# A change to a kernel

A Trainium2 kernel in raw Bass. Each change is traced through the code before it is run; then its result is given, and at the end why.

## The inputs

From the reference program:

~~~python
kernel_name = 'mk_conv_preact_d4_conv_nchw64_2818c5'
~~~

The reference program's inputs, by name, type and shape:

~~~text
x: float32 [8, 64, 96, 96]
L0_conv_W_qkv: float32 [384, 64]
L0_conv_W_out: float32 [64, 128]
L0_conv_b_out: float32 [64]
L0_conv_gamma: float32 [64]
L0_conv_beta: float32 [64]
L1_conv_W_off: float32 [128, 64, 3, 3]
L1_conv_W_conv: float32 [64, 64, 3, 3]
L1_conv_b_conv: float32 [64]
L2_conv_weight: float32 [64, 64, 3, 3]
L2_conv_bias: float32 [64]
L3_conv_weight: float32 [64, 64, 3, 3]
L3_conv_bias: float32 [64]
L3_conv_cm_weight: float32 [27, 72, 3, 3]
L3_conv_cm_bias: float32 [27]
~~~

## The kernel

This version passes the check below. Parts that the changes do not touch are left out, as marked.

~~~python
from contextlib import ExitStack
import concourse.bass as bass
from concourse import mybir
ALU = mybir.AluOpType
ACT = mybir.ActivationFunctionType
AX = mybir.AxisListType
F32 = mybir.dt.float32
I32 = mybir.dt.int32
C = 64
HW = 96
TOK = HW * HW
PAD1 = HW + 2
PAD2 = HW + 4
CHUNK = 1024
NCHUNK = TOK // CHUNK
TILES = TOK // 128
ROWS = 4
RT = HW // ROWS
PAIRS = RT // 2
RN = ROWS * HW
KK = 9
R = 2
DROWS = 8
DN = DROWS * HW
STEP_W = HW + 2 * R - 1
GROUPS = TILES // 2
STEPS = 4
GN = 256
NG = 2
META = 4 * (KK + 4 * KK)
TAB_W = HW + 3
TAB_H = HW + 2
TAB = TAB_H * TAB_W
DIRECTIONS = ((0, 1), (1, -1), (1, 0), (1, 1))
PLANE = 20 * 512
CUT = 80
PIECES = PAD2 * PAD2 // CUT
PARTS = 4
CREDIT = 8
EPS = 1e-5
G_NORM = NCHUNK
G_TAPS = (G_NORM + 1, G_NORM + 1 + 6)
G_CONV = (G_TAPS[1] + 6, G_TAPS[1] + 10)
G_COSINES = G_CONV[1] + 4
G_OFFSETS = G_COSINES + 2
assert G_OFFSETS + PARTS == GROUPS
PLACES = {0: ((), (), (), (), (), ()),
          1: (((0, 0),), (), ((0, 1),), ((0, 2),), ((0, 3),), ((0, None),))}
PART_ORDER = (2, 1, 3, 0)
CONV_PLACES = ((0,), (1, 2), (3, None))
SUM_PLACES = ((0,), (), (), (1,), (), (), (2,), (), (3,), (), (), (None,))
COSINE_PLACES = ((), (0,), (), (), (1,), (), (), (2,), (), (3,), (), (None,))
OFFSET_PLACES = ((0, 1), (2,), (3,))
FAR_BITS = 0x40000000
assert R == 2
class Chain:
    def __init__(self, engine, sem):
        self.engine, self.sem, self.count, self.before = engine, sem, 0, None
    def after(self):
        if self.before is not None:
            self.engine.wait_ge(*self.before)
            self.before = None
        return self.engine
    def own(self, instruction):
        instruction.then_inc(self.sem, 1)
        self.count += 1
        self.before = (self.sem, self.count)
        return self.before
    def named(self, instruction, sem, value):
        instruction.then_inc(sem, 1)
        self.before = (sem, value)
        return self.before
    def at(self, earlier):
        self.engine.wait_ge(*earlier)
        return self.engine
    def restart(self):
        if self.before is not None:
            self.after()
            self.engine.sem_inc(self.sem, 1)
        if self.count:
            self.engine.sem_clear(self.sem)
        self.count = 0
def build(nc, x, Wqkv, Wout, b_out, gamma, beta, Woff, Wconv, b_conv, W2, b2, W3, b3, Wcm, bcm, out):
    NB = x.shape[0]
    NP = NB // 2
    xin = x.rearrange("b c h w -> (b c) (h w)")
    xout = out.rearrange("b c h w -> (b c) (h w)")
    with ExitStack() as ctx:
        def sb(name, shape, dt=F32):
            return ctx.enter_context(nc.sbuf_tensor(name, shape, dt))
        def dram(name, shape):
            return nc.dram_tensor(name, shape, F32, kind="Internal").ap()
        def sem(name):
            s = ctx.enter_context(nc.semaphore(name))
            sems.append(s)
            return s
# ... lines 97 to 105 left out
        T = sb("work", [128, 12 * DN + (DROWS + 2 * R) * STEP_W])
# ... lines 107 to 117 left out
        w2 = sb("w2", [96, 128])
# ... lines 119 to 126 left out
        by = sb("by", [128, TILES, KK])
# ... lines 128 to 137 left out
        zero = sb("zero", [128, 512])
        taps = sb("taps", [128, 2 * R + 2])
# ... lines 140 to 142 left out
        metas = sb("metas", [128, 2, META])
        G = sb("gathered_corners", [128, NG, KK, 4 * C])
        V = sb("sampled", [128, 2, KK * C])
        W = sb("weighted_corners", [128, 4, KK * C])
        VT = sb("sampled_by_channel", [128, 2, 5, GN])
        res = sb("res", [128, GN])
        ob = sb("ob", [128, GN])
        ps = ctx.enter_context(nc.psum_tensor("ps", [128, 8, 512], F32))
# ... lines 151 to 156 left out
        m_mm, m_cp, t1_mm, t1_cp, at_mm, at_cp, y_mm, y_cp = map(sem, (
            "m_mm", "m_cp", "t1_mm", "t1_cp", "at_mm", "at_cp", "y_mm", "y_cp"))
        y_scaled, x1_ready, x1_stored, xn1_ready = map(sem, ("y_scaled", "x1_ready", "x1_stored", "xn1_ready"))
        off_mm, off_read, clipped, parts_x, hats_y, hat_used, u_max, max_tr, deformed = map(sem, (
            "off_mm", "off_read", "clipped", "parts_x", "hats_y", "hat_used", "u_max", "max_tr", "deformed"))
        x1_back, conv_mm, conv_added = map(sem, ("x1_back", "conv_mm", "conv_added"))
        xn2_ready, c2_sum, c2_copied, c2_mm, c2_added = map(sem, ("xn2_ready", "c2_sum", "c2_copied", "c2_mm", "c2_added"))
        x3_stored, xn3_ready = sem("x3_stored"), sem("xn3_ready")
        n_copied, n_squared, n_tr, tab_cp, borders, cst_zeroed = map(sem, (
# ... lines 166 to 174 left out
        meta_loaded = (sem("meta_loaded0"), sem("meta_loaded1"))
        gathered = [sem(f"gathered{i}") for i in range(NG)]
        gather_may_start = sem("gather_may_start")
        weighted, transposed, vt_copied, proj_done, group_added, res_loaded, out_stored = map(sem, (
            "weighted", "transposed", "vt_copied", "proj_done", "group_added", "res_loaded", "out_stored"))
        x_flat1, x_flat2 = R1[:, 0:TOK], R2[:, 0:TOK]
        pad2_1 = R1[:, :].rearrange("p (h w) -> p h w", w=PAD2)
# ... lines 182 to 184 left out
        eq = T[:, 3 * CHUNK:5 * CHUNK]
        eqT = T[:, 5 * CHUNK:7 * CHUNK]
        u_, v_ = T[:, 0:DN], T[:, DN:2 * DN]
        cx = T[:, 2 * DN:6 * DN].rearrange("p (b n) -> p b n", b=4)
        hy = T[:, 6 * DN:8 * DN].rearrange("p (b n) -> p b n", b=2)
        inner, prod, prod2, prod3 = (T[:, q * DN:(q + 1) * DN] for q in range(8, 12))
        steps_x = T[:, 12 * DN:].rearrange("p (h w) -> p h w", w=STEP_W)
        omT = T[:, 0:TILES * 54].rearrange("p (t j) -> p t j", j=54)
        cst_n, cst_0 = (2 * ROWS + 2) * PAD2, TILES * 54
# ... lines 194 to 200 left out
        M = TILES // PARTS * 2 * KK
        coordinate_slots = [R1[:, q * M:(q + 1) * M] for q in range(7)]
        meta_all = R1[:, 7 * M:7 * M + GROUPS * META]
        norm2 = T[0:PIECES, 8000 + 8 * CUT:8000 + 18 * CUT]
        def rows(v):
            return v.rearrange("p (h w) -> p h w", w=HW)
        def setup():
# ... lines 208 to 249 left out
            with nc.Block() as block:
                @block.sync
                def _(sp):
                    for dst, src in loads:
                        sp.dma_start(dst, src).then_inc(setup_dma, 16)
                    sp.wait_ge(setup_v, 1)
                    for dst, src in stores:
                        sp.dma_start(dst, src).then_inc(setup_a, 16)
                    sp.wait_ge(setup_a, 16 * len(stores))
                @block.gpsimd
                def _(pool):
                    chain = Chain(pool, setup_pool)
                    def band(m, size, value, width=128):
                        chain.own(chain.after().memset(m, value))
                        v = m.rearrange("p (g d) -> p g d", d=size)
                        chain.own(chain.after().affine_select(out=v, in_=v, pattern=[[-size, width // size], [0, size]],
                                                              compare_op=ALU.is_ge, fill=0.0, base=0, channel_multiplier=1))
                        chain.own(chain.after().affine_select(out=v, in_=v, pattern=[[size, width // size], [0, size]],
                                                              compare_op=ALU.is_ge, fill=0.0, base=size - 1, channel_multiplier=-1))
# ... lines 269 to 283 left out
                POOL_OPS = 4 * 3 + 6
# ... lines 285 to 380 left out
                def _(sp):
                    for s in sems:
                        sp.sem_clear(s)
        def cosine_weights():
            pieces = []
            for dx in range(3):
                for i in range(2):
                    for dy in range(3):
                        pieces.append((wcs[dx * 8 + i * 4:dx * 8 + i * 4 + 4, dy, 27 * i:27 * i + 27],
                                       Wcm[:, C + 4:C + 8, dy, dx].rearrange("o c -> c o")))
                        for k in range(4):
                            r = 24 + k * 6 + dx * 2 + i
                            pieces.append((wcs[r:r + 1, dy, 27 * i:27 * i + 27],
                                           Wcm[:, C + 3 - k:C + 4 - k, dy, dx].rearrange("o c -> c o")))
            return pieces
        def program(block, p, prepare, sample):
# ... lines 397 to 415 left out
            def conv_rhs(view, border, r, dy, dx, count=ROWS):
                return view[:, bass.ds(r + (border + dy), count), border + dx:border + dx + HW]
            @block.sync
            def _(sp):
                def load_meta(g, slot):
                    sp.dma_start(metas[:, slot, :], meta_before[:, bass.ds(g * META, META)]).then_inc(meta_loaded[slot], 16)
                def load_res(g):
                    sp.dma_start(res[:, :], x3_before[:, bass.ds(g * GN, GN)]).then_inc(res_loaded, 16)
                def store_out(g):
                    sp.wait_ge(group_added, g + 2)
                    sp.dma_start(out_before[:, bass.ds(g * GN, GN)], ob[:, :]).then_inc(out_stored, 16)
                def group(g, e, last=False):
                    load_res(g)
                    if not last:
                        sp.wait_ge(weighted, g * STEPS + CREDIT)
                        load_meta(g + 1, 1 - e)
                    store_out(g)
# ... lines 433 to 450 left out
                def put_tile(t, e):
                    sp.wait_ge(cos_cp, t + 3)
                    for i in range(3):
                        planes = dotd[4 * i:4 * i + 4] if i < 2 else dotd[8:10]
                        of = cs[e][i:128:32] if i < 2 else cs[e][2:4]
                        sp.dma_start(planes[:, bass.ds(t * ROWS + 2, ROWS), 2:2 + HW], rows(of)).then_inc(cos_put[e], 16)
                    sp.wait_ge(tab_cp, t + 1)
                    for i in range(2):
                        src = tabst[:, e, i].rearrange("p r c -> p (r c)")
                        src = bass.AP(src.tensor, src.offset, [list(src.ap[0]), [C, ROWS], [1, 2 * C]])
                        dst = tabp[i, bass.ds(t * ROWS, ROWS), 1:1 + HW, :].rearrange("h w c -> w h c")
                        sp.dma_start(dst, src).then_inc(tab_put[e], 16)
# ... lines 463 to 477 left out
                for k, (sy, sx) in enumerate(DIRECTIONS):
                    shifted = sy * PAD2 + sx
                    sp.dma_start(norm2[:, 2 * CUT:].rearrange("p (i k f) -> p i k f", i=2, f=CUT)[:, :, k, :],
                                 piece(dots_dram[8:10, shifted:shifted + PAD2 * PAD2])).then_inc(dots_loaded, 16)
                sp.dma_start(dots.rearrange("p (k f) -> p k f", f=CUT), piece(dots_dram[0:8, 0:PAD2 * PAD2])).then_inc(dots_loaded, 16)
                sp.wait_ge(tab_cp, RT + 1)
                sp.dma_start(tabp[:, HW:HW + 1, 1:1 + HW, :].rearrange("i h w c -> w i (h c)"),
# ... lines 485 to 489 left out
                def load_cosines(q, e):
                    sp.wait_ge(om_mm, q + 1)
                    r0 = q * (2 * ROWS)
                    run = cst[e][0:24].rearrange("p h w -> p (h w)").shape[1]
                    src = cos_dram[:, bass.ds((r0 + 1) * PAD2 + 1, run)]
                    sp.dma_start(cst[e][0:24].rearrange("p h w -> p (h w)"),
                                 bass.AP(src.tensor, src.offset, [[1, 3], [PAD2 * PAD2, 8], [1, run]])).then_inc(cs_loaded[e], 16)
                    for k, (sy, sx) in enumerate(DIRECTIONS):
                        row = 24 + k * 6
                        src = cos_dram[k:k + 1, bass.ds((r0 + 1 - sy) * PAD2 + (1 - sx), run)]
                        sp.dma_start(cst[e][row:row + 6].rearrange("p h w -> p (h w)"),
                                     bass.AP(src.tensor, src.offset, [[1, 3], [4 * PAD2 * PAD2, 2], [1, run]])).then_inc(cs_loaded[e], 16)
                for h in range(PARTS):
                    g = G_OFFSETS + h
                    for u in range(PAIRS // PARTS):
                        q = h * (PAIRS // PARTS) + u
                        load_cosines(q, q % 2)
                        if sample and u == 0:
# ... lines 508 to 510 left out
                            if g + 1 < GROUPS:
                                sp.wait_ge(weighted, g * STEPS + CREDIT)
                                load_meta(g + 1, (g + 1) % 2)
                if sample:
# ... lines 515 to 525 left out
            def _(pool):
                if not sample:
                    return
                with pool.Fori(0, GROUPS // 2) as j:
                    for e in range(2):
                        idx = metas[:, e, 0:STEPS * KK].bitcast(I32)
                        pool.wait_ge(meta_loaded[e], j * 16 + 16)
                        for s in range(STEPS):
                            pool.wait_ge(weighted, j * (2 * STEPS) + (e * STEPS + s + 1 - NG + CREDIT))
                            pool.sem_inc(gather_may_start, 1)
                            for k in range(KK):
                                pool.indirect_dma_start(
                                    out=G[:, s % NG, k, :], out_offset=None, in_=table,
                                    in_offset=bass.IndirectOffsetOnAxis(ap=idx[:, s * KK + k:s * KK + k + 1], axis=0),
                                ).then_inc(gathered[s % NG], 16)
            @block.vector
            def _(v):
                ch = Chain(v, dve_own)
                def group_norm(q, tiles, eps, affine=False):
# ... lines 545 to 560 left out
                    ch.after()
                    v.nop().then_inc(gn_ready, 1)
                def normalize_lower(out, in_, ready):
                    ch.own(ch.after().tensor_scalar(out[:, HW // 2:, :], in_[:, HW // 2:, :], scale, shift, ALU.mult, ALU.add))
                    ch.after()
                    v.nop().then_inc(ready, 1)
                def zero_border(view, border, side):
                    ch.own(ch.after().memset(view[:, 0:border, :], 0.0))
                    ch.own(ch.after().memset(view[:, side - border:side, :], 0.0))
                    ch.own(ch.after().memset(view[:, border:side - border, 0:border], 0.0))
                    ch.own(ch.after().memset(view[:, border:side - border, side - border:side], 0.0))
                def weigh(g, slot, s, sum_on_pe):
                    b = s % NG
                    v.wait_ge(gathered[b], g * (KK * 16 * STEPS // NG) + KK * 16 * (s // NG + 1))
                    Gs = G[:, b].rearrange("p k (q c) -> p (k q) c", c=C)
                    Gq = G[:, b].rearrange("p k (q c) -> p q k c", c=C)
                    w = metas[:, slot, STEPS * KK + s * 4 * KK:STEPS * KK + (s + 1) * 4 * KK] if isinstance(slot, int) else \
                        metas[:].rearrange("p e m -> p (e m)")[:, bass.ds(slot * META + (STEPS * KK + s * 4 * KK), 4 * KK)]
                    if sum_on_pe:
                        v.wait_ge(transposed, g * STEPS + (s + 2))
                        w4 = w.rearrange("p (k q) -> p q k", q=4).unsqueeze(3).to_broadcast([128, 4, KK, C])
                        ins = ch.after().tensor_tensor(W[:].rearrange("p q (k c) -> p q k c", c=C), Gq, w4, ALU.mult)
                    else:
                        ch.own(ch.after().tensor_tensor(Gs, Gs, w.unsqueeze(2).to_broadcast([128, 4 * KK, C]), ALU.mult))
                        G2 = G[:, b]
                        ch.own(ch.after().tensor_tensor(G2[:, :, 0:2 * C], G2[:, :, 0:2 * C], G2[:, :, 2 * C:4 * C], ALU.add))
                        v.wait_ge(transposed, g * STEPS + (s + 1))
                        ins = ch.after().tensor_tensor(V[:, s % 2].rearrange("p (k c) -> p k c", c=C), G2[:, :, 0:C], G2[:, :, C:2 * C], ALU.add)
                    ch.named(ins, weighted, g * STEPS + (s + 1 + CREDIT))
                def finish(g):
                    v.wait_ge(proj_done, g * 2 + 4)
                    v.wait_ge(res_loaded, g * 16 + 16)
                    v.wait_ge(out_stored, g * 16 + 16)
                    ch.named(ch.after().scalar_tensor_tensor(out=ob[:, :], in0=ps[:, 7, 0:GN], scalar=c_b3, in1=res[:, :], op0=ALU.add, op1=ALU.add),
                              group_added, g + 2)
                def steps_of(g, slot, steps, sum_on_pe=True):
                    if sample:
                        for s in steps:
                            if s is None:
                                finish(g)
                            else:
                                weigh(g, slot, s, sum_on_pe)
                for s_, count in ((y_cp, 1), (off_read, 1), (hat_used, 2), (conv_added, 2), (c2_copied, 4), (c2_added, 4),
                                  (n_tr, 2), (tab_put[0], 32), (tab_put[1], 32), (cos_mm, 2),
                                  (cos_cp, 2), (cos_put[0], 48), (cos_put[1], 48), (om_mm, 2), (om_cp, 2), (om_tr, 2),
                                  (om_tcp, 2), (weighted, CREDIT), (transposed, 2), (vt_copied, 1), (proj_done, 2),
# ... lines 607 to 620 left out
                def stage(c):
                    ch.named(ch.after().tensor_scalar(xs, R1[:, bass.ds(c * CHUNK, CHUNK)], scale, shift, ALU.mult, ALU.add),
                              staged, c + 1)
                def chunk(c, last):
# ... lines 625 to 660 left out
                    if not last:
                        v.wait_ge(y_mm, c + 1)
                        stage(c + 1)
                    v.wait_ge(y_cp, c + 2)
                    for i in range(2):
                        ch.own(ch.after().bn_stats(small[:, 16 + 6 * i:22 + 6 * i], R2[:, bass.ds(c * CHUNK + 512 * i, 512)]))
# ... lines 667 to 684 left out
                ch.after()
                v.nop().then_inc(borders, 1)
                steps_of(G_NORM, G_NORM % 2, (0, 1, 2, 3, None), False)
                v.wait_ge(x1_stored, 16)
                v.wait_ge(xn1_ready, 2)
                zero_border(pad1_2, 1, PAD1)
                ch.after()
                v.nop().then_inc(borders, 1)
                ch.restart()
                nx_b = neg_y[:, :].unsqueeze(1).to_broadcast([128, DROWS, HW])
                for e in range(2):
                    with v.Fori(0, 6) as j:
                        t = j + 6 * e
                        y0 = j * DROWS + 48 * e
                        def place(at):
                            for gi, s in PLACES[tiles_groups[e]][at]:
                                steps_of(j + G_TAPS[e], (j + G_TAPS[e]) % 2, (s,))
# ... lines 702 to 712 left out
                        ch.named(ch.after().scalar_tensor_tensor(out=v3, in0=nx_b, scalar=float(HW - 1), in1=v3, op0=ALU.add, op1=ALU.min),
                                 clipped, t + 1)
                        around = pad2_1[:, bass.ds(y0, DROWS + 2 * R), :]
                        ch.own(v.tensor_tensor(steps_x, around[:, :, 1:], around[:, :, :PAD2 - 1], ALU.subtract))
                        ch.named(ch.after().tensor_reduce(mx, T[:, 0:2 * DN], AX.X, ALU.max, apply_absolute_value=True), u_max, t + 1)
                        place(0)
                        v.wait_ge(max_tr, t + 1)
                        ch.own(ch.after().tensor_reduce(mxrow, ps[0:1, 4, 0:128], AX.X, ALU.max))
                        dst = pad1_2[:, bass.ds(y0 + 1, DROWS), 1:1 + HW]
                        def product(ia, q, to, earlier):
                            if ia == 0:
                                v.wait_ge(parts_x, t * 4 + PART_ORDER.index(q) + 1)
                            return ch.own(ch.at(earlier).tensor_tensor(rows(to), rows(cx[:, q]), steps_x[:, ia:ia + DROWS, q:q + HW], ALU.mult))
                        def combine(to, other, op, earlier):
                            return ch.own(ch.at(earlier).tensor_tensor(to, to, other, op))
                        b0, b1, b2, b3 = inner, prod, prod2, prod3
                        free2 = free3 = ch.before
                        product(0, 2, b0, ch.before)
                        p1 = product(0, 1, b1, free2)
                        for ia in range(2 * R + 1):
                            straight = pad2_1[:, bass.ds(y0 + ia, DROWS), R:R + HW]
                            product(ia, 3, b2, free2)
                            p0 = product(ia, 0, b3, free3)
                            right = combine(rows(b0), straight, ALU.add, p1)
                            far_ones = combine(b2, b3, ALU.subtract, p0)
                            near = combine(b0, b1, ALU.subtract, right)
                            if ia < 2 * R:
                                product(ia + 1, 2, b3, far_ones)
                            whole = combine(b0, b2, ALU.add, near)
                            if ia < 2 * R:
                                p1 = product(ia + 1, 1, b1, near)
                            v.wait_ge(hats_y, t * 5 + (ia + 1))
                            to = dst if ia == 0 else rows(b2)
                            free2 = free3 = ch.named(ch.at(whole).tensor_tensor(to, rows(hy[:, ia % 2]), rows(b0), ALU.mult),
                                                     hat_used, t * 5 + (ia + 1 + 2))
                            if ia > 0:
                                free3 = ch.own(ch.at(free2).tensor_tensor(dst, dst, rows(b2), ALU.add))
                            place(ia + 1)
                            b0, b2, b3 = b3, b0, b2
                        ch.after()
                        v.sem_inc(dve_own, 1)
                        far = v.value_load(mxrow.bitcast(I32))
                        with v.If(far >= FAR_BITS):
                            v.sem_clear(dve_own)
                            cc = Chain(v, dve_own)
                            cc.own(cc.after().tensor_tensor(u3, u3, ny_b, ALU.subtract))
                            cc.own(cc.after().tensor_tensor(v3, v3, nx_b, ALU.subtract))
                            cc.own(cc.after().tensor_copy(dst, zero[:, 0:1].unsqueeze(2).to_broadcast([128, DROWS, HW])))
                            cc.restart()
                            hr, hs = rows(inner), rows(prod)
                            tmp = rows(T[:, 2 * DN:3 * DN])
                            with v.Fori(0, HW) as r:
                                cc.own(cc.after().tensor_scalar(hr, u3, srcpos[:, bass.ds(r, 1)], None, ALU.subtract))
                                cc.own(cc.after().scalar_tensor_tensor(out=hr, in0=hr, scalar=-1.0, in1=hr, op0=ALU.mult, op1=ALU.max))
# ... lines 767 to 769 left out
                                with v.Fori(0, HW) as s:
# ... lines 771 to 776 left out
                                    cc.restart()
                        v.nop().then_inc(deformed, 1)
                        ch.before = None
                        v.sem_clear(dve_own)
# ... lines 781 to 826 left out
                with v.Fori(0, 2) as j:
                    for e in range(12):
                        t = j * 12 + e
                        v.wait_ge(cos_mm, t + 1)
                        for k, (sy, sx) in enumerate(DIRECTIONS):
                            here = pad1_2[:, bass.ds(t * ROWS + 1, ROWS), 1:1 + HW]
                            there = pad1_2[:, bass.ds(t * ROWS + (1 + sy), ROWS), 1 + sx:1 + sx + HW]
                            ins = v.tensor_tensor(rows(pr[e % 2][:, k]), here, there, ALU.mult)
                        ins.then_inc(prods, 1)
                        steps_of(j + G_COSINES, (j + G_COSINES) % 2, COSINE_PLACES[e], False)
                    ch.restart()
# ... lines 838 to 841 left out
                ch.after()
                v.nop().then_inc(cst_zeroed, 1)
                steps_of(G_OFFSETS, G_OFFSETS % 2, OFFSET_PLACES[0], False)
                v.wait_ge(dots_loaded, 96)
# ... lines 846 to 855 left out
                PT, PG = TILES // PARTS, GROUPS // PARTS
# ... lines 857 to 896 left out
            def _(act):
                ch = Chain(act, act_own)
                def affine(out, in_):
                    return nc.scalar.activation(out, in_, ACT.Identity, bias=shift, scale=scale)
                def normalize_upper(out, in_, ready):
                    affine(out[:, :HW // 2, :], in_[:, :HW // 2, :]).then_inc(ready, 1)
                def root(q):
                    act.wait_ge(gn_var, q + 1)
                    nc.scalar.activation(sd, var, ACT.Sqrt).then_inc(gn_sd, 1)
                def turned(g, s):
                    t2, i = s // 2, s % 2
                    if t2 == 0:
                        act.wait_ge(proj_done, g * 2 + (i + 1))
                    act.wait_ge(transposed, g * STEPS + (s + 3))
                    nc.scalar.copy(VT[:, i, 0:4, 128 * t2:128 * t2 + 128], ps[:, 5, :].rearrange("p (k n) -> p k n", k=4))
                    nc.scalar.copy(VT[0:64, i, 4, 128 * t2:128 * t2 + 128], ps[0:64, 6, 0:128]).then_inc(vt_copied, 1)
                def steps_of(g, steps):
                    if sample:
                        for s in steps:
                            if s is not None:
                                turned(g, s)
                if not prepare:
                    with act.Fori(0, GROUPS) as g:
                        steps_of(g, range(STEPS))
                    return
                for i in range(3):
                    act.dma_start(R1[:, 3072 * i:3072 * i + 3072], xp[:, 3072 * i:3072 * i + 3072]).then_inc(x_loaded, 16)
                root(0)
                with act.Fori(0, NCHUNK) as c:
# ... lines 926 to 936 left out
                    for i in range(2):
                        act.wait_ge(q_tr, c * 2 + (i + 1))
                        nc.scalar.copy(half(eqT, i), bank2(i)).then_inc(q_cp, 1)
                    steps_of(c, (2,))
                    act.wait_ge(y_mm, c + 1)
                    nc.scalar.activation(R2[:, bass.ds(c * CHUNK, CHUNK)], bank2(1), ACT.Identity, bias=c_out).then_inc(y_cp, 1)
                    steps_of(c, (3,))
                root(1)
# ... lines 945 to 954 left out
                for e in range(2):
                    with act.Fori(0, 6) as j:
                        t = j + 6 * e
                        def place(at):
                            for gi, s in PLACES[tiles_groups[e]][at]:
                                steps_of(j + G_TAPS[e], (s,))
                        act.wait_ge(clipped, t + 1)
                        for n, q in enumerate(PART_ORDER):
                            end, sign = (q - R + 1, -1.0) if q >= R else (R - q, 1.0)
                            ch.after()
                            ch.own(nc.scalar.activation(cx[:, q], v_, ACT.Relu, bias=taps[:, R - end:R - end + 1], scale=sign))
                            ch.after()
                            ch.named(nc.scalar.activation(cx[:, q], cx[:, q], ACT.Relu, bias=taps[:, 5:6], scale=-1.0), parts_x, t * 4 + (n + 1))
                        for ia in range(2 * R + 1):
                            if ia >= 2:
                                place(ia - 2)
                            act.wait_ge(hat_used, t * 5 + (ia + 1))
                            ch.after()
                            ch.own(nc.scalar.activation(hy[:, ia % 2], u_, ACT.Abs, bias=taps[:, ia:ia + 1]))
                            ch.after()
# ... lines 975 to 986 left out
                with act.Fori(0, 2) as j:
                    for e in range(12):
                        t = j * 12 + e
                        act.wait_ge(c2_sum, t + 1)
                        for r in range(3):
                            p6 = slice(32 * r, 32 * r + 6)
                            ins = nc.scalar.copy(sums[p6, bass.ds(t * ROWS + r, ROWS), :], rows(ps[p6, e % 4, 0:RN]))
                        ins.then_inc(c2_copied, 1)
                        steps_of(j + G_CONV[1], SUM_PLACES[e])
                with act.Fori(0, 2) as j:
# ... lines 997 to 1005 left out
                def feed(t, e):
                    here = pad1_2[:, bass.ds(t * ROWS + 1, ROWS), 1:1 + HW]
                    act.wait_ge(n_tr, t + 1)
                    act.wait_ge(cos_mm, t + 1)
                    nc.scalar.copy(rows(nst[e]), here).then_inc(n_copied, 1)
                    nc.scalar.activation(rows(pr[e][:, 4]), here, ACT.Square).then_inc(n_squared, 1)
                def tabulate(t, e, puts):
                    act.wait_ge(cos_mm, t + 3)
                    act.wait_ge(cos_put[e], puts * 48 + 48)
                    nc.scalar.copy(cs[e], ps[:, e, 0:RN]).then_inc(cos_cp, 1)
                    act.wait_ge(n_tr, t + 3)
                    act.wait_ge(tab_put[e], puts * 32 + 32)
# ... lines 1018 to 1034 left out
                nc.scalar.copy(tabst[:, 0, :, 0, :], carry[:, :, :])
                nc.scalar.copy(tabst[:, 0, :, 1, :], zero[0:HW, 0:2 * C].rearrange("p (i c) -> p i c", i=2)).then_inc(tab_cp, 1)
                act.wait_ge(norm_floor, 1)
                nc.scalar.activation(norm2, norm2, ACT.Sqrt).then_inc(norm_root, 1)
                def biased(q, e):
                    act.wait_ge(om_mm, q + 3)
                    act.wait_ge(om_tr, q + 1)
                    nc.scalar.activation(omt[e], ps[:, e, 0:RN], ACT.Identity, bias=bcm_sb[:, :]).then_inc(om_cp, 1)
                def kept(q, e):
                    act.wait_ge(om_tr, q + 3)
                    nc.scalar.copy(omT[:, bass.ds(q * 6, 6), :].rearrange("p (h a) j -> p h a j", h=2),
                                   ps[:, 2 + e, 0:3 * 128].rearrange("p (a h j) -> p h a j", a=3, h=2)[:, :, :, 0:54]).then_inc(om_tcp, 1)
                def mask(h):
                    act.wait_ge(sig_in, h + 1)
                    nc.scalar.activation(mk, mk, ACT.Sigmoid).then_inc(mask_made, 1)
# ... lines 1050 to 1063 left out
                def group_mean(q, matrix):
                    pe.wait_ge(gn_in, q + 1)
                    pe.matmul(ps[:, 0, 0:2], matrix, st2[:, :], start=True, stop=True).then_inc(gn_avg, 1)
                def project(i):
                    for k in range(5):
                        mm = pe.matmul(ps[64 * i:64 * i + 64, 7, 0:GN], w3[:, k, :], VT[:, i, k, :], start=k == 0, stop=k == 4,
                                       tile_position=(0, 64 * i))
                    mm.then_inc(proj_done, 1)
# ... lines 1072 to 1088 left out
                def steps_of(g, steps, sum_on_pe=True):
                    if sample:
                        for s in steps:
                            if s is not None:
                                turn(g, s, sum_on_pe)
# ... lines 1094 to 1146 left out
                def offset_bank(e, j, b):
                    for k in range(KK):
                        mm = pe.matmul(ps[:, b, 0:RN], woff[:, e, k, :], conv_rhs(pad2_1, 2, j * 16 + 4 * b, k // 3 - 1, k % 3 - 1),
                                       start=k == 0, stop=k == KK - 1)
                    if b == 3:
                        mm.then_inc(off_mm, 1)
                def offset_tile(e, j, following):
                    t = j + 6 * e
                    pe.wait_ge(u_max, t + 1)
                    pe.matmul(ps[0:1, 4, 0:128], mx, ident[:, :], start=True, stop=True).then_inc(max_tr, 1)
                    for at in range(6):
                        for gi, s in PLACES[tiles_groups[e]][at]:
                            steps_of(j + G_TAPS[e], (s,))
                        if at < 4 and following is not None:
                            if at == 0:
                                pe.wait_ge(off_read, t + 2)
                            offset_bank(*following, at)
# ... lines 1164 to 1172 left out
                def conv_quadrants(q):
                    b = 2 * (q % 2)
                    pe.wait_ge(conv_added, q + 1)
                    for k in range(KK):
                        for i in range(2):
                            im = slice(64 * i, 64 * i + 64)
                            for h in range(2):
                                to = slice(64 * h, 64 * h + 64)
                                rhs = conv_rhs(pad1_2, 1, (2 * q + (h + i) % 2) * ROWS, k // 3 - 1, k % 3 - 1)
                                mm = pe.matmul(ps[to, b + i, 0:RN], wconv[im, k, im], rhs[im],
                                               start=k == 0, stop=k == KK - 1, tile_position=(64 * i, 64 * h))
                    mm.then_inc(conv_mm, 1)
# ... lines 1185 to 1240 left out
                def turn_offsets(q, e):
                    pe.wait_ge(om_cp, q + 3)
                    pe.wait_ge(om_tcp, q + 1)
                    for a in range(3):
                        mm = pe.matmul(ps[:, 2 + e, 128 * a:128 * a + 128], omt[e][:, 128 * a:128 * a + 128], ident[:, :],
                                       start=True, stop=True)
                    mm.then_inc(om_tr, 1)
# ... lines 1248 to 1255 left out
        def stage(p, prepare, sample):
            with nc.Block() as block:
                program(block, p, prepare, sample)
            with nc.Block() as block:
                @block.sync
                def _(sp):
                    for s in sems:
                        if s not in gathered:
                            sp.sem_clear(s)
                @block.gpsimd
                def _(pool):
                    if sample:
                        for s in gathered:
                            pool.wait_ge(s, KK * 16 * STEPS // NG * GROUPS)
                        pool.dma_reset(range(gathered[0].num, gathered[-1].num + 1))
                        for s in gathered:
                            pool.sem_clear(s)
        stage(0, prepare=True, sample=False)
# ... lines 1274 to 1276 left out
        stage(NP, prepare=False, sample=True)
_INS = ["x", "L0_conv_W_qkv", "L0_conv_W_out", "L0_conv_b_out", "L0_conv_gamma", "L0_conv_beta", "L1_conv_W_off",
        "L1_conv_W_conv", "L1_conv_b_conv", "L2_conv_weight", "L2_conv_bias", "L3_conv_weight", "L3_conv_bias",
        "L3_conv_cm_weight", "L3_conv_cm_bias"]
def kernel(**inputs):
# ... lines 1282 to 1287 left out
    for name in _INS:
        a = _np.ascontiguousarray(inputs[name])
        arrays[f"in_{name}_dram"] = a
        args.append(nc.dram_tensor(f"in_{name}_dram", a.shape, _mybir.dt.from_np(a.dtype), kind="ExternalInput").ap())
    out = nc.dram_tensor("out_0_dram", inputs["x"].shape, _mybir.dt.float32, kind="ExternalOutput").ap()
# ... lines 1293 to 1296 left out
~~~

## The check

Each version is built for the chip and then run in the instruction-level simulator with its race detector on. The run must end, and the outputs must be finite and agree with the reference within bounds. A version can fail by a data race, a semaphore race, a deadlock, NaN or inf, wrong values, a read of memory that it has not written, or a refusal by the build. The simulator fills memory that was never written with NaN and refuses most reads of bytes that still belong to an earlier tile.

## Change 1, to the kernel above

~~~diff
--- before.py
+++ after.py
@@ -28,6 +28,7 @@
 GN = 256
 NG = 2
 META = 4 * (KK + 4 * KK)
+WTS = STEPS * 4 * KK
 TAB_W = HW + 3
 TAB_H = HW + 2
 TAB = TAB_H * TAB_W
@@ -46,7 +47,6 @@
 assert G_OFFSETS + PARTS == GROUPS
 PLACES = {0: ((), (), (), (), (), ()),
           1: (((0, 0),), (), ((0, 1),), ((0, 2),), ((0, 3),), ((0, None),))}
-PART_ORDER = (2, 1, 3, 0)
 CONV_PLACES = ((0,), (1, 2), (3, None))
 SUM_PLACES = ((0,), (), (), (1,), (), (), (2,), (), (3,), (), (), (None,))
 COSINE_PLACES = ((), (0,), (), (), (1,), (), (), (2,), (), (3,), (), (None,))
@@ -143,6 +143,7 @@
         metas = sb("metas", [128, 2, META])
         G = sb("gathered_corners", [128, NG, KK, 4 * C])
         V = sb("sampled", [128, 2, KK * C])
+        wact = sb("weights_of_group", [128, WTS])
         W = sb("weighted_corners", [128, 4, KK * C])
         VT = sb("sampled_by_channel", [128, 2, 5, GN])
         res = sb("res", [128, GN])
@@ -159,6 +160,7 @@
         y_scaled, x1_ready, x1_stored, xn1_ready = map(sem, ("y_scaled", "x1_ready", "x1_stored", "xn1_ready"))
         off_mm, off_read, clipped, parts_x, hats_y, hat_used, u_max, max_tr, deformed = map(sem, (
             "off_mm", "off_read", "clipped", "parts_x", "hats_y", "hat_used", "u_max", "max_tr", "deformed"))
+        steps_made, chosen_free, defaults = map(sem, ("steps_made", "chosen_free", "defaults"))
         x1_back, conv_mm, conv_added = map(sem, ("x1_back", "conv_mm", "conv_added"))
         xn2_ready, c2_sum, c2_copied, c2_mm, c2_added = map(sem, ("xn2_ready", "c2_sum", "c2_copied", "c2_mm", "c2_added"))
         x3_stored, xn3_ready = sem("x3_stored"), sem("xn3_ready")
@@ -175,6 +177,7 @@
         meta_loaded = (sem("meta_loaded0"), sem("meta_loaded1"))
         gathered = [sem(f"gathered{i}") for i in range(NG)]
         gather_may_start = sem("gather_may_start")
+        lower_weighed = sem("lower_weighed")
         weighted, transposed, vt_copied, proj_done, group_added, res_loaded, out_stored = map(sem, (
             "weighted", "transposed", "vt_copied", "proj_done", "group_added", "res_loaded", "out_stored"))
         x_flat1, x_flat2 = R1[:, 0:TOK], R2[:, 0:TOK]
@@ -185,9 +188,10 @@
         eq = T[:, 3 * CHUNK:5 * CHUNK]
         eqT = T[:, 5 * CHUNK:7 * CHUNK]
         u_, v_ = T[:, 0:DN], T[:, DN:2 * DN]
-        cx = T[:, 2 * DN:6 * DN].rearrange("p (b n) -> p b n", b=4)
+        near_w, far_w, right = (T[:, q * DN:(q + 1) * DN] for q in range(2, 5))
         hy = T[:, 6 * DN:8 * DN].rearrange("p (b n) -> p b n", b=2)
-        inner, prod, prod2, prod3 = (T[:, q * DN:(q + 1) * DN] for q in range(8, 12))
+        near = [T[:, q * DN:(q + 1) * DN] for q in (8, 9)]
+        far = [T[:, q * DN:(q + 1) * DN] for q in (10, 11)]
         steps_x = T[:, 12 * DN:].rearrange("p (h w) -> p h w", w=STEP_W)
         omT = T[:, 0:TILES * 54].rearrange("p (t j) -> p t j", j=54)
         cst_n, cst_0 = (2 * ROWS + 2) * PAD2, TILES * 54
@@ -581,7 +585,13 @@
                         w4 = w.rearrange("p (k q) -> p q k", q=4).unsqueeze(3).to_broadcast([128, 4, KK, C])
                         ins = ch.after().tensor_tensor(W[:].rearrange("p q (k c) -> p q k c", c=C), Gq, w4, ALU.mult)
                     else:
-                        ch.own(ch.after().tensor_tensor(Gs, Gs, w.unsqueeze(2).to_broadcast([128, 4 * KK, C]), ALU.mult))
+                        if prepare:
+                            ch.own(ch.after().tensor_tensor(Gs, Gs, w.unsqueeze(2).to_broadcast([128, 4 * KK, C]), ALU.mult))
+                        else:
+                            upper = G[:, b].rearrange("p k (q c) -> p k q c", c=C)[:, :, 0:2, :]
+                            w2 = w.rearrange("p (k q) -> p k q", q=4)[:, :, 0:2].unsqueeze(3).to_broadcast([128, KK, 2, C])
+                            ch.own(ch.after().tensor_tensor(upper, upper, w2, ALU.mult))
+                            v.wait_ge(lower_weighed, g * STEPS + (s + 1))
                         G2 = G[:, b]
                         ch.own(ch.after().tensor_tensor(G2[:, :, 0:2 * C], G2[:, :, 0:2 * C], G2[:, :, 2 * C:4 * C], ALU.add))
                         v.wait_ge(transposed, g * STEPS + (s + 1))
@@ -600,7 +610,7 @@
                                 finish(g)
                             else:
                                 weigh(g, slot, s, sum_on_pe)
-                for s_, count in ((y_cp, 1), (off_read, 1), (hat_used, 2), (conv_added, 2), (c2_copied, 4), (c2_added, 4),
+                for s_, count in ((y_cp, 1), (off_read, 1), (hat_used, 2), (chosen_free, 1), (conv_added, 2), (c2_copied, 4), (c2_added, 4),
                                   (n_tr, 2), (tab_put[0], 32), (tab_put[1], 32), (cos_mm, 2),
                                   (cos_cp, 2), (cos_put[0], 48), (cos_put[1], 48), (om_mm, 2), (om_cp, 2), (om_tr, 2),
                                   (om_tcp, 2), (weighted, CREDIT), (transposed, 2), (vt_copied, 1), (proj_done, 2),
@@ -713,54 +723,52 @@
                         ch.named(ch.after().scalar_tensor_tensor(out=v3, in0=nx_b, scalar=float(HW - 1), in1=v3, op0=ALU.add, op1=ALU.min),
                                  clipped, t + 1)
                         around = pad2_1[:, bass.ds(y0, DROWS + 2 * R), :]
-                        ch.own(v.tensor_tensor(steps_x, around[:, :, 1:], around[:, :, :PAD2 - 1], ALU.subtract))
+                        ch.named(v.tensor_tensor(steps_x, around[:, :, 1:], around[:, :, :PAD2 - 1], ALU.subtract), steps_made, t + 1)
                         ch.named(ch.after().tensor_reduce(mx, T[:, 0:2 * DN], AX.X, ALU.max, apply_absolute_value=True), u_max, t + 1)
                         place(0)
                         v.wait_ge(max_tr, t + 1)
                         ch.own(ch.after().tensor_reduce(mxrow, ps[0:1, 4, 0:128], AX.X, ALU.max))
                         dst = pad1_2[:, bass.ds(y0 + 1, DROWS), 1:1 + HW]
-                        def product(ia, q, to, earlier):
+                        def row_weight(ia, earlier):
+                            v.wait_ge(hats_y, t * 5 + (ia + 1))
+                            to = dst if ia == 0 else rows(near[ia % 2])
+                            return ch.named(ch.at(earlier).tensor_tensor(to, rows(hy[:, ia % 2]), rows(near[ia % 2]), ALU.mult),
+                                            hat_used, t * 5 + (ia + 1 + 2))
+                        def accumulate(ia, earlier):
+                            ch.named(ch.at(earlier).tensor_tensor(dst, dst, rows(near[ia % 2]), ALU.add), chosen_free, t * 4 + (ia + 1))
+                        ch.after()
+                        whole = weighted_row = None
+                        for ia in range(2 * R + 1):
+                            n, f = near[ia % 2], far[ia % 2]
+                            straight = pad2_1[:, bass.ds(y0 + ia, DROWS), R:R + HW]
+                            v.wait_ge(defaults, t * 5 + (ia + 1))
+                            f_chosen = ch.own(v.copy_predicated(rows(f), rows(right), steps_x[:, ia:ia + DROWS, R + 1:R + 1 + HW]))
+                            n_chosen = ch.own(v.copy_predicated(rows(n), rows(right), steps_x[:, ia:ia + DROWS, R:R + HW]))
+                            if ia > 0:
+                                weighted_row = row_weight(ia - 1, whole)
                             if ia == 0:
-                                v.wait_ge(parts_x, t * 4 + PART_ORDER.index(q) + 1)
-                            return ch.own(ch.at(earlier).tensor_tensor(rows(to), rows(cx[:, q]), steps_x[:, ia:ia + DROWS, q:q + HW], ALU.mult))
-                        def combine(to, other, op, earlier):
-                            return ch.own(ch.at(earlier).tensor_tensor(to, to, other, op))
-                        b0, b1, b2, b3 = inner, prod, prod2, prod3
-                        free2 = free3 = ch.before
-                        product(0, 2, b0, ch.before)
-                        p1 = product(0, 1, b1, free2)
-                        for ia in range(2 * R + 1):
-                            straight = pad2_1[:, bass.ds(y0 + ia, DROWS), R:R + HW]
-                            product(ia, 3, b2, free2)
-                            p0 = product(ia, 0, b3, free3)
-                            right = combine(rows(b0), straight, ALU.add, p1)
-                            far_ones = combine(b2, b3, ALU.subtract, p0)
-                            near = combine(b0, b1, ALU.subtract, right)
-                            if ia < 2 * R:
-                                product(ia + 1, 2, b3, far_ones)
-                            whole = combine(b0, b2, ALU.add, near)
-                            if ia < 2 * R:
-                                p1 = product(ia + 1, 1, b1, near)
-                            v.wait_ge(hats_y, t * 5 + (ia + 1))
-                            to = dst if ia == 0 else rows(b2)
-                            free2 = free3 = ch.named(ch.at(whole).tensor_tensor(to, rows(hy[:, ia % 2]), rows(b0), ALU.mult),
-                                                     hat_used, t * 5 + (ia + 1 + 2))
-                            if ia > 0:
-                                free3 = ch.own(ch.at(free2).tensor_tensor(dst, dst, rows(b2), ALU.add))
+                                v.wait_ge(parts_x, t + 1)
+                            f_part = ch.own(ch.at(f_chosen).tensor_tensor(f, far_w, f, ALU.mult))
+                            n_part = ch.own(ch.at(n_chosen).tensor_tensor(n, near_w, n, ALU.mult))
+                            f_whole = ch.own(ch.at(f_part).tensor_tensor(rows(f), rows(f), straight, ALU.add))
+                            if ia > 1:
+                                accumulate(ia - 1, weighted_row)
+                            whole = ch.own(ch.at(f_whole).tensor_tensor(n, n, f, ALU.add))
                             place(ia + 1)
-                            b0, b2, b3 = b3, b0, b2
+                        weighted_row = row_weight(2 * R, whole)
+                        accumulate(2 * R, weighted_row)
                         ch.after()
                         v.sem_inc(dve_own, 1)
-                        far = v.value_load(mxrow.bitcast(I32))
-                        with v.If(far >= FAR_BITS):
+                        largest = v.value_load(mxrow.bitcast(I32))
+                        with v.If(largest >= FAR_BITS):
                             v.sem_clear(dve_own)
                             cc = Chain(v, dve_own)
                             cc.own(cc.after().tensor_tensor(u3, u3, ny_b, ALU.subtract))
                             cc.own(cc.after().tensor_tensor(v3, v3, nx_b, ALU.subtract))
                             cc.own(cc.after().tensor_copy(dst, zero[:, 0:1].unsqueeze(2).to_broadcast([128, DROWS, HW])))
                             cc.restart()
-                            hr, hs = rows(inner), rows(prod)
-                            tmp = rows(T[:, 2 * DN:3 * DN])
+                            hr, hs = rows(near_w), rows(far_w)
+                            tmp = rows(right)
                             with v.Fori(0, HW) as r:
                                 cc.own(cc.after().tensor_scalar(hr, u3, srcpos[:, bass.ds(r, 1)], None, ALU.subtract))
                                 cc.own(cc.after().scalar_tensor_tensor(out=hr, in0=hr, scalar=-1.0, in1=hr, op0=ALU.mult, op1=ALU.max))
@@ -916,8 +924,27 @@
                             if s is not None:
                                 turned(g, s)
                 if not prepare:
+                    def weigh_lower(g, s):
+                        b = s % NG
+                        act.wait_ge(gathered[b], g * (KK * 16 * STEPS // NG) + KK * 16 * (s // NG + 1))
+                        if s == 0:
+                            weights = metas[:].rearrange("p e m -> p (e m)")[:, bass.ds(g % 2 * META + STEPS * KK, WTS)]
+                            ch.after()
+                            ch.own(nc.scalar.copy(wact[:, :], weights))
+                            ch.after()
+                        for k in range(KK):
+                            for q in range(2, 4):
+                                corner = G[:, b, k, C * q:C * q + C]
+                                n = (s * KK + k) * 4 + q
+                                ins = nc.scalar.activation(corner, corner, ACT.Identity, bias=zero[:, 0:1], scale=wact[:, n:n + 1])
+                        ins.then_inc(lower_weighed, 1)
                     with act.Fori(0, GROUPS) as g:
-                        steps_of(g, range(STEPS))
+                        for s in range(STEPS):
+                            weigh_lower(g, s)
+                            if s > 0:
+                                turned(g, s - 1)
+                        turned(g, STEPS - 1)
+                        ch.restart()
                     return
                 for i in range(3):
                     act.dma_start(R1[:, 3072 * i:3072 * i + 3072], xp[:, 3072 * i:3072 * i + 3072]).then_inc(x_loaded, 16)
@@ -959,15 +986,30 @@
                             for gi, s in PLACES[tiles_groups[e]][at]:
                                 steps_of(j + G_TAPS[e], (s,))
                         act.wait_ge(clipped, t + 1)
-                        for n, q in enumerate(PART_ORDER):
-                            end, sign = (q - R + 1, -1.0) if q >= R else (R - q, 1.0)
-                            ch.after()
-                            ch.own(nc.scalar.activation(cx[:, q], v_, ACT.Relu, bias=taps[:, R - end:R - end + 1], scale=sign))
-                            ch.after()
-                            ch.named(nc.scalar.activation(cx[:, q], cx[:, q], ACT.Relu, bias=taps[:, 5:6], scale=-1.0), parts_x, t * 4 + (n + 1))
+                        def default_neighbours(ia):
+                            if ia == 0:
+                                act.wait_ge(steps_made, t + 1)
+                                act.wait_ge(chosen_free, t * 4 + 1)
+                            elif ia == 2:
+                                act.wait_ge(hat_used, t * 5 + 3)
+                            elif ia > 2:
+                                act.wait_ge(chosen_free, t * 4 + ia)
+                            nc.scalar.mul(rows(near[ia % 2]), steps_x[:, ia:ia + DROWS, R - 1:R - 1 + HW], -1.0)
+                            nc.scalar.mul(rows(far[ia % 2]), steps_x[:, ia:ia + DROWS, R - 2:R - 2 + HW], -1.0).then_inc(defaults, 1)
+                        nc.scalar.activation(right, v_, ACT.Relu)
+                        default_neighbours(0)
+                        ch.after()
+                        ch.own(nc.scalar.activation(near_w, v_, ACT.Abs))
+                        ch.after()
+                        ch.own(nc.scalar.activation(far_w, near_w, ACT.Relu, bias=taps[:, 3:4]))
+                        ch.own(nc.scalar.activation(near_w, near_w, ACT.Relu, bias=taps[:, 5:6], scale=-1.0))
+                        ch.after()
+                        ch.named(nc.scalar.activation(near_w, near_w, ACT.Identity, bias=taps[:, 5:6], scale=-1.0), parts_x, t + 1)
+                        default_neighbours(1)
                         for ia in range(2 * R + 1):
                             if ia >= 2:
                                 place(ia - 2)
+                                default_neighbours(ia)
                             act.wait_ge(hat_used, t * 5 + (ia + 1))
                             ch.after()
                             ch.own(nc.scalar.activation(hy[:, ia % 2], u_, ACT.Abs, bias=taps[:, ia:ia + 1]))
~~~

### Trace

1. The hunks in order:
- Constants: WTS = 4·4·9 = 144 is added; PART_ORDER goes.
- SBUF: `wact` [128,144] is added.
- Semaphores: steps_made, chosen_free, defaults and lower_weighed are added through `sem`.
- T views: cx and inner..prod3 become near_w, far_w, right (T 2..5 DN), near (8, 9) and far (10, 11). hy stays at 6..8.
- DVE weigh: with prepare False, only corners 0 and 1 are multiplied, then lower_weighed is awaited.
- Seeds: chosen_free gets 1.
- DVE deformation: products become two predicated copies, two products and sums; accumulate increments chosen_free.
- The far branch has new names for its scratch.
- ACT, prepare False: weigh_lower on corners 2 and 3, interleaved with turned.
- ACT deformation: default_neighbours, near_w, far_w, right; increments of defaults and parts_x.

2. Names and space. `w2` is local to weigh, and the outer w2 tensor keeps its name elsewhere. `far = v.value_load` became `largest`, so on the printed lines near, far and right resolve to the enclosing views. wact costs 576 bytes per partition. The total cannot be formed, as tensors are left out.

3. Is the lower weighing indexed correctly? META = 180, and the weights begin at STEPS*KK = 36; 36+144 = 180 ends exactly at the slot. n = (s·9+k)·4+q matches the DVE layout s·36 + k·4 + q. For s=0, k=0, q=2, n = 2; for s=3, k=8, q=3, n = 143, the last column.

4. Is wact read before it is written? `ch.own(nc.scalar.copy(wact...))` is followed by `ch.after()`, which waits for act_own 1; restart then clears it after that wait, on the same engine. The copy itself follows the gathered wait, and gathers follow meta_loaded. The slot's reload needs weighted from the group before, which DVE reaches only after lower_weighed. That closes both directions.

5. Can G race? ACT writes channels 2C..4C while DVE multiplies 0..2C: disjoint bytes. The add follows `v.wait_ge(lower_weighed, g * STEPS + (s + 1))`; ACT makes exactly one increment per step, from 0. The next gather into b waits for weighted of that step. These pairs are ordered, provided the left-out prepare-False DVE calls use the branch with sum_on_pe False; those calls are not printed.

6. Does weigh_lower(g,s) before turned(g,s-1) block? The gather for step s needs weighted of step s-2. That needs lower_weighed of s-2, already issued, and a transpose of step s-4, whose copy is also already issued. No cycle appears on the printed lines; turn is partly left out.

7. Is the deformation arithmetic the same? The old hats `Abs(u + taps[ia])` imply taps 2,1,0,-1,-2 if rows are offsets ia-2, and the old clipping implies taps[5] = 1. Setup is left out. Then near_w = 1-relu(1-|v|) and far_w = relu(|v|-1), equal to the old clipping for |v| < 2; from 2.0 up the branch recomputes. Defaults -S1 and -S0 are replaced by S2 and S3 where relu(v) is nonzero. The values agree. Whether copy_predicated takes an F32 mask, the Trainium skill does not say.

8. Ordering at tile 0, row 0. ACT waits clipped 1, steps_made 1, and chosen_free 0·4+1 = 1, met by the seed. It writes right, near[0], far[0] and brings defaults to 1. DVE waits defaults 1, copies, waits parts_x 1, and forms whole(0). parts_x follows the final near_w write and, on ACT's strict FIFO, far_w. No accumulate occurs, since ia > 1 is false.

9. Row 1. ACT runs default_neighbours(1) with no wait: defaults 2. DVE does its copies, then row_weight(0), which writes dst and brings hat_used from 2 to 3. There is still no accumulate: chosen_free = 1.

10. Row 2. ACT waits `hat_used, t * 5 + 3` = 3, which row_weight(0) gives, and makes defaults 3. DVE passes its wait for 3, does row_weight(1) (hat_used 4), then accumulate(1): chosen_free goes from 1 to 2, matching the named value t*4+(1+1). After this row it is 2.

11. Row 3: what value does ACT ask for? `elif ia > 2: act.wait_ge(chosen_free, t * 4 + ia)` gives 0+3 = 3. Buffer near[1] was last read by accumulate(1), whose value is 2; so 3 names accumulate(2), a row later than the reuse needs. Where is accumulate(2) issued? In DVE iteration ia=3, under `if ia > 1: accumulate(ia - 1, weighted_row)`, after `v.wait_ge(defaults, t * 5 + (ia + 1))` = 4. defaults reaches 4 only from default_neighbours(3) on ACT.

12. Could another increment break this? The printed seed entry is (chosen_free, 1), and the other printed increments come solely from accumulate: four per tile, consistent with the next tile's t*4+1 = 5. A seed for defaults is absent from the printed entries, and it would make the first read unguarded. ACT's FIFO cannot move past its wait, and DVE cannot reach accumulate(2) before its own wait. So ACT stands at chosen_free ≥ 3 (value 2) and DVE at defaults ≥ 4 (value 3). Place steps add nothing to either counter, and this also occurs in stage 0, where sample is False.

13. The hats as another route: before row 3, ACT makes the hat for row 2 under hat_used ≥ 3, which is met. The hat for row 3 is after the blocked call. DVE's row_weight(2) also sits after its wait for defaults 4. Neither can release the other.

14. Other reuse: default(0) covers the previous tile's accumulate(4), and default(1) follows it on ACT. The next write of right is behind clipped, after DVE's last predicated read. No race precedes the stall on these lines.

15. Ranking: the cycle at tile 0, row 3 of stage 0 is certain on every schedule. A build refusal over the mask dtype would come sooner but has nothing printed behind it. The forecast is a deadlock between ACT and DVE.

Verdict before the run: it deadlocks (chance of passing: 4 in 100).

### Result

The version was refused by the build.

~~~text
AssertionError: copy_predicated: mask has dtype dt.float32, which must be a 1-, 2- or 4-byte integer dtype (int8, uint8, int16, uint16, int32 or uint32); the engine tests the mask's raw bits, so pass a same-size integer bitcast of a float mask, e.g. mask.bitcast(dt.uint32) (the compiler back end: "Expect argument datatype to be of type" followed by those six)
  line 1315, in build: stage(0, prepare=True, sample=False)
  line 1300, in stage: program(block, p, prepare, sample)
  line 545, in program: @block.vector
  line 745, in _: f_chosen = ch.own(v.copy_predicated(rows(f), rows(right), steps_x[:, ia:ia + DROWS, R + 1:R + 1 + HW]))
~~~

## Trying a fix

The message refuses dt.float32 as a mask at line 745, `f_chosen`: the mask is `rows(right)`, a view of the F32 tensor T that the change passes unconverted. Step 7 left this question open. The next line, `n_chosen`, passes the same mask. `right` holds relu(v), so its bits are zero where nothing is to be copied; only a same-size integer view is missing, and `right.bitcast(I32)` supplies it at both places without another buffer. Steps 11 and 12 already found the stall behind the refusal: ACT asks for `chosen_free` 3 at row 3 although accumulate(1), the last reader of near[1], gives 2. The value for row ia is t*4 + ia - 1, for rows 3 and 4 alike, and that wait is mended too.

~~~diff
--- before.py
+++ after.py
@@ -743,6 +743,6 @@
                             straight = pad2_1[:, bass.ds(y0 + ia, DROWS), R:R + HW]
                             v.wait_ge(defaults, t * 5 + (ia + 1))
-                            f_chosen = ch.own(v.copy_predicated(rows(f), rows(right), steps_x[:, ia:ia + DROWS, R + 1:R + 1 + HW]))
-                            n_chosen = ch.own(v.copy_predicated(rows(n), rows(right), steps_x[:, ia:ia + DROWS, R:R + HW]))
+                            f_chosen = ch.own(v.copy_predicated(rows(f), rows(right.bitcast(I32)), steps_x[:, ia:ia + DROWS, R + 1:R + 1 + HW]))
+                            n_chosen = ch.own(v.copy_predicated(rows(n), rows(right.bitcast(I32)), steps_x[:, ia:ia + DROWS, R:R + HW]))
                             if ia > 0:
                                 weighted_row = row_weight(ia - 1, whole)
@@ -994,5 +994,5 @@
                                 act.wait_ge(hat_used, t * 5 + 3)
                             elif ia > 2:
-                                act.wait_ge(chosen_free, t * 4 + ia)
+                                act.wait_ge(chosen_free, t * 4 + (ia - 1))
                             nc.scalar.mul(rows(near[ia % 2]), steps_x[:, ia:ia + DROWS, R - 1:R - 1 + HW], -1.0)
                             nc.scalar.mul(rows(far[ia % 2]), steps_x[:, ia:ia + DROWS, R - 2:R - 2 + HW], -1.0).then_inc(defaults, 1)
~~~

Both masks become int32 views of unchanged bits. Rows 3 and 4 now wait for accumulate(1) and accumulate(2), counts t*4+2 and t*4+3, each issued one DVE row earlier, so the cycle opens and near is still free before reuse. No space or semaphore is added. The remaining risk is a race or a refusal in the new ACT weighing or in left-out lines, which seems moderate. Chance of passing: 84 in 100.

The patched version passed the check.

The run confirms that the two bitcasts and the new wait together pass; it was not run on a chip. It tested neither hunk alone, so the step from `ia` to `ia - 1` rests on the recount. The patch cures both faults, adds no order and gives up no part of the change.

## Why change 1 failed

The rule that decides the refusal comes from the message: the mask of `copy_predicated` has an integer dtype, and its raw bits are tested. Before the change these lines had no predicated copy; they multiplied clipped F32 parts in `product`, where a float operand is right.

The second fault has its own rule: a wait that frees a buffer must name a count that is not reached before that buffer's last reader, and the increment that reaches it must not depend on a signal that the waiter gives only after the wait. At tile 0 `near[1]` is free at `chosen_free` 2. A wait for one count more is answered only by an accumulate that sits behind the `defaults` which the waiter still owes. The old code had no such exchange: DVE alone wrote and reused its product buffers. No run showed the stall, since the build stopped first.

On a chip. The build refuses this version, so no program exists and nothing reaches a chip.

The trace in hindsight. Step 7 met the deciding place and left the mask's dtype open; step 15 then set the refusal aside as having "nothing printed behind it". Legality of the mask was in effect assumed, although the operand was new. The printed code showed an instruction absent from the printed parts of the passing kernel, a mask computed by `ACT.Relu` in an F32 tensor, and no bitcast, while the same file writes `mxrow.bitcast(I32)` and `.bitcast(I32)` on the gather indices where integers are needed. A build refusal precedes any deadlock, so it had to be weighed first.

Step 7 also took "nonzero" as an arithmetic test and did not ask what -0.0 means to a raw-bit test. Here a -0.0 would do no harm where v is zero, if step 7's `taps` values hold, because both weights are then 0.

Steps 8 to 13 recount correctly, but the cycle they find could only come second. Step 15's "certain on every schedule" holds only for a program that builds.

To carry over. When a change introduces `copy_predicated`, check the dtype of the mask first: it must be an integer type, with a float mask passed as a same-size bitcast, and since the raw bits are tested, check that -0.0 cannot stand for false, or that a copy made there does no harm.
